# A change to a kernel

A Trainium2 kernel in raw Bass for eight cores. Each change is traced through the code before it is run; then its result is given, and at the end why.

## The inputs

From the reference program:

~~~python
kernel_name = 'mk_conv_preact_d2_conv_nhwc256_b5a441'
_drawn_inputs = setup_inputs
def setup_inputs(seed: int = 0):
    np.random.seed(seed)
    _w = jnp.asarray
    def _rec_inputs():
        import jax
        import jax.numpy as jnp
        _gk = jax.random.key(seed)
        x = -8.268e-05 + 0.9999 * jax.random.normal(jax.random.fold_in(_gk, 1), (16, 112, 112, 256), jnp.float32)
        return x
    x = _rec_inputs()
    def _L0_conv_setup():
        import jax, jax.numpy as jnp
        import numpy as np
        @jax.custom_vjp
        def ste_sign(x):
            return jnp.where(x >= 0, jnp.ones((), x.dtype), -jnp.ones((), x.dtype))
        def _ste_fwd(x):
            return (ste_sign(x), x)
        def _ste_bwd(x, g):
            return (g * (jnp.abs(x) <= 1).astype(g.dtype),)
        ste_sign.defvjp(_ste_fwd, _ste_bwd)
        key = jax.random.key(seed)
        k1, k2 = jax.random.split(key)
        x = jax.random.normal(k1, (16, 112, 112, 256), dtype=jnp.float32)
        kernel = jax.random.normal(k2, (3, 3, 256, 1), dtype=jnp.float32) * 0.1
        return {'x': x, 'kernel': kernel}
    _L0_conv_all = _L0_conv_setup()
    _L0_conv_in = {k: v for k, v in _L0_conv_all.items() if k in ('kernel', )}
    del _L0_conv_all
    def _L1_conv_setup():
        import jax, jax.numpy as jnp
        import numpy as np
        @jax.custom_vjp
        def ste_sign(x):
            return jnp.where(x >= 0, jnp.ones((), x.dtype), -jnp.ones((), x.dtype))
        def _ste_fwd(x):
            return (ste_sign(x), x)
        def _ste_bwd(x, g):
            return (g * (jnp.abs(x) <= 1).astype(g.dtype),)
        ste_sign.defvjp(_ste_fwd, _ste_bwd)
        key = jax.random.key(seed)
        k1, k2 = jax.random.split(key)
        x = jax.random.normal(k1, (16, 112, 112, 256), dtype=jnp.float32)
        kernel = jax.random.normal(k2, (3, 3, 256, 1), dtype=jnp.float32) * 0.1
        return {'x': x, 'kernel': kernel}
    _L1_conv_all = _L1_conv_setup()
    _L1_conv_in = {k: v for k, v in _L1_conv_all.items() if k in ('kernel', )}
    del _L1_conv_all
    return {
        "x": x,
        "L0_conv_kernel": _L0_conv_in["kernel"],
        "L1_conv_kernel": _L1_conv_in["kernel"],
    }
def setup_inputs(seed=0):
    import zlib
    import numpy as np
    out = dict(_drawn_inputs(seed))
    spreads = {}
    factors = {}
    for name, (base, spread) in spreads.items():
        noise = np.random.default_rng([zlib.crc32(name.encode()), seed]).standard_normal(out[name].shape)
        drawn = base * np.exp(spread * noise) if base else spread * noise
        out[name] = jnp.asarray(drawn.astype(out[name].dtype))
    for name, factor in factors.items():
        out[name] = (out[name] * factor).astype(out[name].dtype)
    return out
~~~

## The kernel

This version passes the check below.

~~~python
from contextlib import ExitStack
import numpy as np
import concourse.bass as bass
from concourse import mybir
from concourse.bass_utils import run_bass_kernel_spmd
ALU = mybir.AluOpType
ACT = mybir.ActivationFunctionType
F32 = mybir.dt.float32
BF16 = mybir.dt.bfloat16
FP8 = mybir.dt.float8e4
U32 = mybir.dt.uint32
BYTE = mybir.dt.uint8
NCORES = 8
N, H, W, C = 16, 112, 112, 256
GROUP = 8
CC = C // NCORES
GROUPS = CC // GROUP
ITEMS = GROUPS * N
LAYERS = 2
TAPS = 3
M = 128
PITCH = H + 1
BAND_ROW = TAPS * PITCH
LAYER_BANDS = GROUP * BAND_ROW
GROUP_BANDS = LAYERS * LAYER_BANDS
FIRST_BANDS = LAYER_BANDS + M - PITCH
REGION = GROUP_BANDS + M - PITCH + 1
ROW_W = M + REGION
BAND_RING = 2
COPIES = 28
PAIR = 2
PAIRS = ITEMS // PAIR
GROUP_PAIRS = N // PAIR
BUFFERS = 15
FETCHED = 8
SLOTS = 2
SLOT_PITCH = 256
MEAN1_AT = PAIR * W
MEANS0_AT = MEAN1_AT + PAIR
HALVES = 2
HALF = GROUP // HALVES
BANK_CHANNELS = 512 // SLOT_PITCH
LEAD = 4
PLACE_PAIR, STORE_ROWS_PAIR, LOAD_BANDS_PAIR = 0, 1, 3
WARM_UP = (56, 10, 4)
RING = 2
SUMS = 8
HALVED = 1
CONSTANTS = 10
FIRST_FILLS = 4
AVERAGERS = 2
GAPS = 3
DMA = 16
STEEP = 2.0 ** 120
def twice(half_word):
    return float(np.array([half_word << 16 | half_word], np.uint32).view(np.float32)[0])
def sign_conv_kernel(nc, x, k, out):
    band_rows = nc.dram_tensor("band_rows", [COPIES, GROUPS, ROW_W], BYTE, kind="Internal").ap()
    with ExitStack() as ctx:
        def sb(name, shape, dt):
            return ctx.enter_context(nc.sbuf_tensor(name, shape, dt))
        def sem(name):
            return ctx.enter_context(nc.semaphore(name))
        pairs = sb("pairs", [H, BUFFERS, GROUP, PAIR, W], F32)
        bands = sb("bands", [H + 1, BAND_RING, REGION], FP8)
        signs = [sb(f"signs{layer}", [H + 1, RING, GROUP, PAIR, W + 2], BF16) for layer in range(LAYERS)]
        unread = [sb(f"unread{layer}", [H, RING, GROUP, W], BF16) for layer in range(LAYERS)]
        pair_sums = sb("pair_sums", [H, SUMS, 2 * PAIR], F32)
        means = sb("means", [H, SLOTS, 2 * PAIR], F32)
        conv_sums = sb("conv_sums", [H, SUMS, PAIR], F32)
        compared = sb("compared", [H, GROUP, W], BF16)
        steep = sb("steep", [H, GROUP, W], BF16)
        averager = sb("averager", [H, H], F32)
        minus_averager = sb("minus_averager", [H, H], F32)
        idle = sb("idle", [H, M], BF16)
        probe = sb("probe", [H, 1], BF16)
        row_taps = sb("row_taps", [COPIES, GROUPS, GROUP, LAYERS, TAPS, TAPS], F32)
        rows = sb("rows", [COPIES, ROW_W], FP8)
        taps = sb("taps", [LAYERS * CC, TAPS, TAPS], F32)
        tap_sums = sb("tap_sums", [LAYERS * CC, 3, TAPS], F32)
        sum_rows = sb("sum_rows", [LAYERS * CC, BAND_ROW + 1], FP8)
        slots = ctx.enter_context(nc.psum_tensor("slots", [M, SLOTS, GROUP, SLOT_PITCH], F32))
        idle_set = sem("idle_set")
        rows_cleared = sem("rows_cleared")
        constants_set = sem("constants_set")
        first_ones_set = sem("first_ones_set")
        row_taps_loaded = sem("row_taps_loaded")
        row_taps_signed = sem("row_taps_signed")
        taps_placed = sem("taps_placed")
        taps_loaded = sem("taps_loaded")
        taps_signed = sem("taps_signed")
        tap_sums_ready = sem("tap_sums_ready")
        sum_rows_ready = sem("sum_rows_ready")
        rows_stored = sem("rows_stored")
        layer1_loaded = sem("layer1_loaded")
        bands_loaded = [sem(f"bands_loaded{g}") for g in range(GROUPS)]
        loaded = [sem(f"loaded{b}") for b in range(BUFFERS)]
        stored = [sem(f"stored{b}") for b in range(BUFFERS)]
        image_sum_ready = sem("image_sum_ready")
        conv_sum_ready = sem("conv_sum_ready")
        own_mean0_ready = sem("own_mean0_ready")
        totals_ready = sem("totals_ready")
        means_ready = sem("means_ready")
        means_taken = sem("means_taken")
        compared_ready = sem("compared_ready")
        steep_ready = sem("steep_ready")
        first_sign0_ready = sem("first_sign0_ready")
        sign0_ready = sem("sign0_ready")
        conv0_ready = sem("conv0_ready")
        sign1_ready = sem("sign1_ready")
        conv1_ready = sem("conv1_ready")
        added = sem("added")
        def pair(p):
            return pairs[:, p % BUFFERS, :, :, :]
        def item(i):
            return pairs[:, i // PAIR % BUFFERS, :, i % PAIR, :]
        def channels_of(half):
            return slice(half * HALF, (half + 1) * HALF)
        def slot_of(i):
            j = i % PAIR
            return slots[0:H, i // PAIR % SLOTS, :, j * W:(j + 1) * W]
        def means1_and_carried(p):
            return slots[0:H, p % SLOTS, 0, MEAN1_AT:MEANS0_AT + PAIR]
        def means1(p):
            return slots[0:H, p % SLOTS, 0, MEAN1_AT:MEANS0_AT]
        def minus_mean1(i):
            return means[:, i // PAIR % SLOTS, i % PAIR:i % PAIR + 1]
        def own_mean0(i):
            return slots[0:H, i // PAIR, i % PAIR * BANK_CHANNELS, MEANS0_AT:MEANS0_AT + 1]
        def minus_mean0(i):
            at = PAIR + i % PAIR
            return means[:, i // PAIR % SLOTS, at:at + 1]
        def image_sums(p):
            return pair_sums[:, (p - SLOTS) % SUMS, PAIR:2 * PAIR]
        def image_sum(i):
            return image_sums(i // PAIR)[:, i % PAIR:i % PAIR + 1]
        def sign_of(layer, i, channels):
            return signs[layer][0:H, i // PAIR % RING, channels, i % PAIR, 1:W + 1]
        def halved(p):
            return p >= PAIRS - HALVED
        def place_taps(g):
            row = rows[:, M:M + GROUP_BANDS].rearrange("r (l c d t) -> r l c d t", l=LAYERS, d=TAPS, t=PITCH)
            for dy in range(TAPS):
                nc.vector.tensor_scalar(row[:, :, :, :, TAPS - 1 - dy],
                                        row_taps[:, g, :, :, dy, :].rearrange("r c l d -> r l c d"),
                                        -4.0, None, ALU.mult, saturate=False).then_inc(taps_placed, 1)
        def load_bands(queue, g, first, end, signal):
            for h in range(0, H, COPIES):
                src = bass.AP(band_rows.tensor, g * ROW_W + M + 1 - h + first,
                              [[GROUPS * ROW_W - 1, COPIES], [1, end - first]])
                queue.dma_start(bands[h:h + COPIES, g % BAND_RING, first:end].bitcast(BYTE), src).then_inc(signal, DMA)
        def load_sums(queue, g):
            for layer in range(LAYERS):
                channel = layer * CC + g * GROUP
                where = bands[H:H + 1, g % BAND_RING, layer * LAYER_BANDS:(layer + 1) * LAYER_BANDS]
                queue.dma_start(where.bitcast(BYTE).rearrange("p (c t) -> p c t", c=GROUP),
                                sum_rows[channel:channel + GROUP, 0:BAND_ROW].bitcast(BYTE)
                                ).then_inc(bands_loaded[g], DMA)
        block = ctx.enter_context(nc.Block())
        @block.sync
        def _(sp):
            def load(p):
                if p >= BUFFERS:
                    sp.wait_ge(stored[p % BUFFERS], p // BUFFERS * DMA)
                sp.dma_start(pair(p), x[p]).then_inc(loaded[p % BUFFERS], DMA)
            def store(p, channels):
                sp.dma_start(out[p, :, channels, :, :], pair(p)[:, channels, :, :]).then_inc(stored[p % BUFFERS], DMA)
            def store_rows(g):
                sp.wait_ge(taps_placed, TAPS * (g + 1))
                sp.dma_start(band_rows[:, g, :], rows[:, :].bitcast(BYTE)).then_inc(rows_stored, DMA)
            sp.dma_start(row_taps[:, :, :, :, :, :].rearrange("r g c l a b -> r (g c l a b)"),
                         bass.AP(k.tensor, 0, [[0, COPIES], [1, CC * LAYERS * TAPS * TAPS]])
                         ).then_inc(row_taps_loaded, DMA)
            load(0)
            store_rows(0)
            load(1)
            sp.wait_ge(sum_rows_ready, 3)
            load_sums(sp, 0)
            sp.wait_ge(constants_set, GAPS)
            sp.wait_ge(rows_stored, DMA)
            load_bands(sp, 0, FIRST_BANDS, REGION - 1, layer1_loaded)
            for p in range(2, FETCHED):
                load(p)
            for p in range(PAIRS):
                if halved(p):
                    for half in range(HALVES):
                        sp.wait_ge(added, HALVES * p + half + 1)
                        store(p, channels_of(half))
                else:
                    sp.wait_ge(added, HALVES * (p + 1))
                    store(p, slice(0, GROUP))
                if p + FETCHED < PAIRS:
                    load(p + FETCHED)
                g = p // GROUP_PAIRS + 1
                if g < GROUPS and p % GROUP_PAIRS == STORE_ROWS_PAIR:
                    store_rows(g)
                if g < GROUPS and p % GROUP_PAIRS == LOAD_BANDS_PAIR:
                    sp.wait_ge(rows_stored, DMA * (g + 1))
                    if g >= BAND_RING:
                        sp.wait_ge(conv1_ready, HALVES * GROUP_PAIRS * (g - 1))
                    load_bands(sp, g, 0, REGION - 1, bands_loaded[g])
                    load_sums(sp, g)
            for b in range(BUFFERS):
                sp.wait_ge(stored[b], sum(HALVES if halved(p) else 1 for p in range(PAIRS) if p % BUFFERS == b) * DMA)
        @block.gpsimd
        def _(pool):
            mean = 1.0 / (H * W * GROUP)
            fills = [(averager[:, :], mean), (minus_averager[:, :], -mean),
                     (bands[96:H + 1, :, GROUP_BANDS:].bitcast(F32), 0.0),
                     (signs[0][96:H + 1, 1, :, :, :].bitcast(F32), twice(0xBF80))]
            fills += [(signs[1][96:H + 1, r, :, :, :].bitcast(F32), twice(0x3F80)) for r in range(RING)]
            fills += [(signs[layer][0:H, :, :, :, edge:edge + 1], beside)
                      for layer, beside in enumerate((-0.5, 0.5)) for edge in (0, W + 1)]
            for count, (where, value) in enumerate(fills):
                if count == FIRST_FILLS:
                    pool.wait_ge(taps_placed, TAPS)
                    pool.wait_ge(first_ones_set, 1)
                if count:
                    pool.wait_ge(constants_set, count)
                nc.gpsimd.memset(where, value).then_inc(constants_set, 1)
            def clip0(i):
                nc.gpsimd.tensor_scalar(sign_of(0, i, slice(0, GROUP)), (compared if i % PAIR else steep)[:, :, :],
                                        0.0, -1.0, ALU.min, ALU.max).then_inc(sign0_ready, 1)
            def total(p):
                pool.wait_ge(conv_sum_ready, PAIR * (p + 1))
                if p >= SUMS:
                    pool.wait_ge(means_ready, p - SUMS + 1)
                nc.gpsimd.tensor_tensor(pair_sums[:, p % SUMS, 0:PAIR], image_sums(p), conv_sums[:, p % SUMS, :],
                                        ALU.add).then_inc(totals_ready, 1)
            total(0)
            for p in range(PAIRS - 1):
                if p + SLOTS < PAIRS:
                    even, odd = (p + SLOTS) * PAIR, (p + SLOTS) * PAIR + 1
                    pool.wait_ge(means_taken, p + 1)
                    if p:
                        pool.wait_ge(sign0_ready, PAIR * p)
                    nc.gpsimd.tensor_scalar(steep[:, :, :], item(even), minus_mean0(even), STEEP,
                                            ALU.add, ALU.mult).then_inc(steep_ready, 1)
                    pool.wait_ge(conv0_ready, p + 1)
                    pool.wait_ge(steep_ready, p + 1)
                    clip0(even)
                    pool.wait_ge(compared_ready, p + 1)
                    clip0(odd)
                total(p + 1)
        @block.scalar
        def _(act):
            def sum_image(i):
                p = i // PAIR
                if i % PAIR == 0:
                    act.wait_ge(loaded[p % BUFFERS], (p // BUFFERS + 1) * DMA)
                if p >= SUMS:
                    act.wait_ge(totals_ready, p - SUMS + 1)
                if i >= RING:
                    act.wait_ge(image_sum_ready, i - RING + 1)
                nc.scalar.activation(unread[0][:, i % RING, :, :], item(i), ACT.Copy, scale=-1.0,
                                     accum_out=image_sum(i)).then_inc(image_sum_ready, 1)
            def sum_conv(i):
                p = i // PAIR
                act.wait_ge(conv0_ready, p + 1)
                if p >= SUMS:
                    act.wait_ge(totals_ready, p - SUMS + 1)
                if i >= RING:
                    act.wait_ge(conv_sum_ready, i - RING + 1)
                nc.scalar.activation(unread[1][:, i % RING, :, :], slot_of(i), ACT.Copy,
                                     accum_out=conv_sums[:, p % SUMS, i % PAIR:i % PAIR + 1]).then_inc(conv_sum_ready, 1)
            def compare(i):
                p = i // PAIR - SLOTS
                act.wait_ge(means_taken, p + 1)
                if p:
                    act.wait_ge(sign0_ready, PAIR * p)
                nc.scalar.activation(compared[:, :, :], item(i), ACT.Sign, bias=minus_mean0(i)).then_inc(compared_ready, 1)
            for layer in range(LAYERS):
                act.dma_start(taps[layer * CC:(layer + 1) * CC, :, :], k[:, layer, :, :]).then_inc(taps_loaded, DMA)
            act.wait_ge(idle_set, 1)
            nc.scalar.activation(probe[:, :], idle[:, 0:1], ACT.Sign)
            sum_image(0)
            act.wait_ge(constants_set, GAPS)
            act.wait_ge(rows_stored, DMA)
            load_bands(act, 0, 0, FIRST_BANDS, bands_loaded[0])
            summed = SLOTS * PAIR
            for i in range(1, summed):
                sum_image(i)
            for p in range(PAIRS):
                for j in range(PAIR):
                    sum_conv(p * PAIR + j)
                end = min(summed + 2 * PAIR, (p + 1 + LEAD) * PAIR, ITEMS)
                for i in range(summed, end):
                    sum_image(i)
                summed = end
                if p + SLOTS < PAIRS:
                    compare((p + SLOTS) * PAIR + 1)
        @block.vector
        def _(dve):
            nc.vector.memset(idle[:, :].bitcast(U32), 0).then_inc(idle_set, 1)
            nc.vector.memset(rows[:, :].bitcast(U32), 0).then_inc(rows_cleared, 1)
            dve.wait_ge(row_taps_loaded, DMA)
            nc.vector.tensor_scalar(row_taps[:, 0, :, :, :, :], row_taps[:, 0, :, :, :, :], 0.0, 0.5, ALU.is_ge, ALU.subtract
                                    ).then_inc(row_taps_signed, 1)
            dve.wait_ge(rows_cleared, 1)
            dve.wait_ge(row_taps_signed, 1)
            place_taps(0)
            nc.vector.memset(signs[0][96:H + 1, 0, :, :, :].bitcast(F32), twice(0xBF80)).then_inc(first_ones_set, 1)
            dve.wait_ge(taps_loaded, LAYERS * DMA)
            nc.vector.tensor_scalar(taps[:, :, :], taps[:, :, :], 0.0, 0.5,
                                    ALU.is_ge, ALU.subtract).then_inc(taps_signed, 1)
            dve.wait_ge(taps_signed, 1)
            upper, lower, whole = (tap_sums[:, s, :] for s in range(3))
            nc.vector.tensor_tensor(upper, taps[:, 0, :], taps[:, 1, :], ALU.add).then_inc(tap_sums_ready, 1)
            nc.vector.tensor_tensor(lower, taps[:, 1, :], taps[:, 2, :], ALU.add).then_inc(tap_sums_ready, 1)
            dve.wait_ge(tap_sums_ready, 2)
            nc.vector.tensor_tensor(whole, upper, taps[:, 2, :], ALU.add).then_inc(tap_sums_ready, 1)
            dve.wait_ge(tap_sums_ready, 3)
            sums = sum_rows[:, 0:BAND_ROW].rearrange("c (d t) -> c d t", d=TAPS)
            nc.vector.tensor_scalar(sums, whole.unsqueeze(2).broadcast_to([LAYERS * CC, TAPS, PITCH]),
                                    2.0, None, ALU.mult, saturate=False).then_inc(sum_rows_ready, 1)
            dve.wait_ge(sum_rows_ready, 1)
            nc.vector.tensor_scalar(sums[:, :, 0], lower, 2.0, None, ALU.mult,
                                    saturate=False).then_inc(sum_rows_ready, 1)
            nc.vector.tensor_scalar(sums[:, :, H - 1], upper, 2.0, None, ALU.mult,
                                    saturate=False).then_inc(sum_rows_ready, 1)
            nc.vector.tensor_scalar(row_taps[:, 1:, :, :, :, :], row_taps[:, 1:, :, :, :, :], 0.0, 0.5, ALU.is_ge, ALU.subtract
                                    ).then_inc(row_taps_signed, 1)
            dve.wait_ge(first_ones_set, 1)
            def sign0(i):
                dve.wait_ge(own_mean0_ready, i + 1)
                nc.vector.tensor_scalar(sign_of(0, i, slice(0, GROUP)), item(i), own_mean0(i), 1.0,
                                        ALU.is_ge, ALU.subtract).then_inc(first_sign0_ready, 1)
            def take_means(p):
                dve.wait_ge(means_ready, p + 1)
                if p + SLOTS < PAIRS:
                    nc.vector.tensor_copy(means[:, p % SLOTS, :], means1_and_carried(p)).then_inc(means_taken, 1)
                else:
                    nc.vector.tensor_copy(means[:, p % SLOTS, 0:PAIR], means1(p)).then_inc(means_taken, 1)
            def bit1(p, half):
                if p >= RING:
                    dve.wait_ge(conv1_ready, HALVES * (p - RING + 1))
                channels = channels_of(half)
                for i in range(p * PAIR, (p + 1) * PAIR):
                    nc.vector.scalar_tensor_tensor(sign_of(1, i, channels), slot_of(i)[:, channels, :], minus_mean1(i),
                                                   item(i)[:, channels, :], ALU.subtract, ALU.is_le).then_inc(sign1_ready, 1)
            def add(p, half):
                dve.wait_ge(conv1_ready, HALVES * p + half + 1)
                channels = channels_of(half)
                where = pair(p)[:, channels, :, :]
                taken = slots[0:H, p % SLOTS, channels, 0:PAIR * W].rearrange("h c (j w) -> h c j w", j=PAIR)
                nc.vector.tensor_tensor(where, where, taken, ALU.subtract).then_inc(added, 1)
            for i in range(SLOTS * PAIR):
                sign0(i)
            for p in range(PAIRS):
                take_means(p)
                dve.wait_ge(means_taken, p + 1)
                for half in range(HALVES):
                    bit1(p, half)
                for half in range(HALVES):
                    add(p, half)
                g = p // GROUP_PAIRS + 1
                if g < GROUPS and p % GROUP_PAIRS == PLACE_PAIR:
                    dve.wait_ge(row_taps_signed, 2)
                    dve.wait_ge(rows_stored, DMA * g)
                    place_taps(g)
        @block.tensor
        def _(pe):
            def warm_up(count):
                for _ in range(count):
                    nc.tensor.matmul(slots[:, SLOTS - 1, GROUP - 1, 0:M], idle[:, :], idle[:, :], start=True, stop=True,
                                     skip_group_check=True)
            def bring_own_mean0(i):
                pe.wait_ge(image_sum_ready, i + 1)
                nc.tensor.matmul(own_mean0(i), minus_averager[:, :], image_sum(i),
                                 start=True, stop=True, skip_group_check=True).then_inc(own_mean0_ready, 1)
            def bring_means(p):
                pe.wait_ge(totals_ready, p + 1)
                if p + SLOTS < PAIRS:
                    pe.wait_ge(image_sum_ready, (p + SLOTS + 1) * PAIR)
                    where, what = means1_and_carried(p), pair_sums[:, p % SUMS, :]
                else:
                    where, what = means1(p), pair_sums[:, p % SUMS, 0:PAIR]
                nc.tensor.matmul(where, averager[:, :], what,
                                 start=False, stop=True, skip_group_check=True).then_inc(means_ready, 1)
            def conv(layer, p, half, channels=None):
                g = p // GROUP_PAIRS
                channels = channels or range(half * HALF, (half + 1) * HALF)
                if layer == 1:
                    pe.wait_ge(sign1_ready, (HALVES * p + half + 1) * PAIR)
                elif p < SLOTS:
                    pe.wait_ge(first_sign0_ready, (p + 1) * PAIR)
                else:
                    pe.wait_ge(sign0_ready, (p - SLOTS + 1) * PAIR)
                    pe.wait_ge(added, HALVES * (p - SLOTS) + half + 1)
                if p == 0 and half == 0:
                    pe.wait_ge(constants_set, CONSTANTS)
                    if layer == 1:
                        pe.wait_ge(layer1_loaded, H // COPIES * DMA)
                if layer == 0 and p % GROUP_PAIRS == 0 and half == 0:
                    pe.wait_ge(bands_loaded[g], (H // COPIES + LAYERS) * DMA)
                for c in channels:
                    for dx in range(TAPS):
                        at = ((layer * GROUP + c) * TAPS + dx) * PITCH
                        last = nc.tensor.matmul(
                            slots[:, p % SLOTS, c, 0:PAIR * W], bands[:, g % BAND_RING, at:at + M],
                            signs[layer][:, p % RING, c, :, dx:dx + W],
                            start=(layer == 0 and c % BANK_CHANNELS == 0 and dx == 0),
                            stop=(layer == 1 and dx == TAPS - 1), skip_group_check=True)
                if layer == 1:
                    last.then_inc(conv1_ready, 1)
                elif channels.stop == GROUP:
                    last.then_inc(conv0_ready, 1)
            pe.wait_ge(idle_set, 1)
            warm_up(WARM_UP[0])
            pe.wait_ge(constants_set, AVERAGERS)
            bring_own_mean0(0)
            warm_up(WARM_UP[1])
            bring_own_mean0(1)
            warm_up(WARM_UP[2])
            conv(0, 0, 0)
            conv(0, 0, 1)
            bring_own_mean0(2)
            bring_own_mean0(3)
            conv(0, 1, 0)
            conv(0, 1, 1)
            bring_means(0)
            for p in range(PAIRS):
                conv(1, p, 0)
                conv(1, p, 1)
                if p + SLOTS < PAIRS:
                    conv(0, p + SLOTS, 0, range(0, BANK_CHANNELS))
                if p + 1 < PAIRS:
                    bring_means(p + 1)
                if p + SLOTS < PAIRS:
                    conv(0, p + SLOTS, 0, range(BANK_CHANNELS, HALF))
                    conv(0, p + SLOTS, 1)
def build_program():
    nc = bass.Bass("TRN2", target_bir_lowering=False)
    x = nc.dram_tensor("x", [PAIRS, H, GROUP, PAIR, W], F32, kind="ExternalInput").ap()
    k = nc.dram_tensor("k", [CC, LAYERS, TAPS, TAPS], F32, kind="ExternalInput").ap()
    out = nc.dram_tensor("out", [PAIRS, H, GROUP, PAIR, W], F32, kind="ExternalOutput").ap()
    sign_conv_kernel(nc, x, k, out)
    return nc
def kernel(x, L0_conv_kernel, L1_conv_kernel):
    x = np.asarray(x).reshape(N // PAIR, PAIR, H, W, NCORES, GROUPS, GROUP).transpose(4, 5, 0, 2, 6, 1, 3)
    x = np.ascontiguousarray(x).reshape(NCORES, PAIRS, H, GROUP, PAIR, W)
    k = np.stack([np.asarray(a).reshape(TAPS, TAPS, C).transpose(2, 0, 1)
                  for a in (L0_conv_kernel, L1_conv_kernel)], axis=1)
    in_maps = [{"x": x[c], "k": np.ascontiguousarray(k[c * CC:(c + 1) * CC])} for c in range(NCORES)]
    res = run_bass_kernel_spmd(build_program(), in_maps, core_ids=list(range(NCORES)))
    out = np.stack([res.results[c]["out"] for c in range(NCORES)])
    out = out.reshape(NCORES, GROUPS, N // PAIR, H, GROUP, PAIR, W).transpose(2, 5, 3, 6, 0, 1, 4)
    return np.ascontiguousarray(out).reshape(N, H, W, C)
~~~

## The check

Each version is built for the chip and then run in the instruction-level simulator with its race detector on. The run must end, and the outputs must be finite and agree with the reference within bounds. A version can fail by a data race, a semaphore race, a deadlock, NaN or inf, wrong values, a read of memory that it has not written, or a refusal by the build. The simulator fills memory that was never written with NaN and refuses most reads of bytes that still belong to an earlier tile. The race detector takes semaphore waits and drains, with what follows from them, as order. Queue order serves between TensorE's matmuls and transposes, except in the row-tile case below; on another engine it does not order a compute instruction's write after an earlier compute instruction's read, whatever the distance. It also counts as data races, when nothing orders them, two engines on one PSUM bank and 32-partition quadrant, reads included; two matmuls from different row tiles of one tiling mode into one bank and quadrant; and two Pool instructions in which different Q7 cores both read or both write the same 16 partitions, the cores being counted from each operand's start partition. A wait on an engine's compute instruction covers its earlier compute instructions. Most reads of SBUF or PSUM bytes last written under another tensor's name are refused, padding included.

## Change 1, to the kernel above

~~~diff
--- before.py
+++ after.py
@@ -42,10 +42,12 @@
 BANK_CHANNELS = 512 // SLOT_PITCH
 LEAD = 4
 PLACE_PAIR, STORE_ROWS_PAIR, LOAD_BANDS_PAIR = 0, 1, 3
-WARM_UP = (56, 10, 4)
+WARM_UP = (34, 9, 5, 5, 7)
+LAST_WARM_UP = 4
+WARM_W = 512
 RING = 2
 SUMS = 8
-HALVED = 1
+HALVED = 2
 CONSTANTS = 10
 FIRST_FILLS = 4
 AVERAGERS = 2
@@ -72,7 +74,7 @@
         steep = sb("steep", [H, GROUP, W], BF16)
         averager = sb("averager", [H, H], F32)
         minus_averager = sb("minus_averager", [H, H], F32)
-        idle = sb("idle", [H, M], BF16)
+        idle = sb("idle", [H, WARM_W], BF16)
         probe = sb("probe", [H, 1], BF16)
         row_taps = sb("row_taps", [COPIES, GROUPS, GROUP, LAYERS, TAPS, TAPS], F32)
         rows = sb("rows", [COPIES, ROW_W], FP8)
@@ -351,7 +353,9 @@
                 dve.wait_ge(means_taken, p + 1)
                 for half in range(HALVES):
                     bit1(p, half)
-                for half in range(HALVES):
+                if p == PAIRS - 1:
+                    add(p - 1, HALVES - 1)
+                for half in range(HALVES - 1 if p == PAIRS - 2 else HALVES):
                     add(p, half)
                 g = p // GROUP_PAIRS + 1
                 if g < GROUPS and p % GROUP_PAIRS == PLACE_PAIR:
@@ -362,8 +366,13 @@
         def _(pe):
             def warm_up(count):
                 for _ in range(count):
-                    nc.tensor.matmul(slots[:, SLOTS - 1, GROUP - 1, 0:M], idle[:, :], idle[:, :], start=True, stop=True,
-                                     skip_group_check=True)
+                    nc.tensor.matmul(slots[:, SLOTS - 1, GROUP - BANK_CHANNELS:GROUP, :].rearrange("m c w -> m (c w)"),
+                                     idle[:, 0:M], idle[:, :], start=True, stop=True, skip_group_check=True)
+            def keep_warm(slot, count):
+                for _ in range(count):
+                    nc.tensor.matmul(slots[:, slot, 0:BANK_CHANNELS, 0:PAIR * W], idle[:, 0:M],
+                                     idle[:, 0:BANK_CHANNELS * PAIR * W].rearrange("h (c w) -> h c w", c=BANK_CHANNELS),
+                                     start=False, stop=True, skip_group_check=True)
             def bring_own_mean0(i):
                 pe.wait_ge(image_sum_ready, i + 1)
                 nc.tensor.matmul(own_mean0(i), minus_averager[:, :], image_sum(i),
@@ -416,8 +425,10 @@
             conv(0, 0, 1)
             bring_own_mean0(2)
             bring_own_mean0(3)
+            warm_up(WARM_UP[3])
             conv(0, 1, 0)
             conv(0, 1, 1)
+            keep_warm(1, WARM_UP[4])
             bring_means(0)
             for p in range(PAIRS):
                 conv(1, p, 0)
@@ -426,6 +437,9 @@
                     conv(0, p + SLOTS, 0, range(0, BANK_CHANNELS))
                 if p + 1 < PAIRS:
                     bring_means(p + 1)
+                if p == PAIRS - 2:
+                    pe.wait_ge(added, HALVES * p + 1)
+                    keep_warm(p % SLOTS, LAST_WARM_UP)
                 if p + SLOTS < PAIRS:
                     conv(0, p + SLOTS, 0, range(BANK_CHANNELS, HALF))
                     conv(0, p + SLOTS, 1)
~~~

### Trace

**Step 1. The hunks, in order.**
- Constants: `WARM_UP` becomes five counts, `LAST_WARM_UP = 4` and `WARM_W = 512` are new, and `HALVED` goes from 1 to 2. The last changes `halved(p)`, hence the `sp` stores and the `stored[b]` totals.
- `idle` widens from 128 to 512 BF16 columns.
- `vector`: add(30,1) moves behind the bit1 calls of pair 31. This touches `added`, slot 0 and `pair(30)`.
- `warm_up` now writes 512 columns of slot 1, channels 6 and 7. `keep_warm` is new and writes channels 0 and 1 of a given slot with `start=False`.
- `warm_up(WARM_UP[3])` is added before conv(0,1,0), and `keep_warm(1, 7)` before bring_means(0).
- At p = 30, PE waits on `added` and runs `keep_warm(0, 4)`.

**Step 2. Sizes and operands.** PAIRS = 4*16/2 = 32. `slots` takes 2*8*256*4 = 16 KiB per partition, which is all eight banks. Slot 0 holds banks 0 to 3 and slot 1 holds banks 4 to 7, two channels to a bank. Slice `slots[:, 1, 6:8, :]` is contiguous, so `(c w)` gives 512 fp32, exactly bank 7. The moving operand `idle[:, :]` is [112, 512] and the stationary one is [112, 128], both legal. For `keep_warm` the output is [128, 2, 224] with channel pitch 256, all in one bank. Its moving operand is 448 columns viewed as [112, 2, 224], so the shapes agree. Does `idle` hold written bytes throughout? `memset(idle[:, :].bitcast(U32), 0)` covers all 512 columns, and PE waits `idle_set`. The growth is 768 bytes. The largest tensor, `pairs`, is 107520 bytes and the total is about 154 KB, far from the limit.

**Step 3. Warm-up in bank 7.** Could a wider `start=True` matmul erase something live? The own means lie at column 226 of channels 0 and 2, so in banks 0 and 1 (slot 0) and 4 and 5 (slot 1). None is in bank 7. During `warm_up(WARM_UP[3])`, vector may run sign0(2) or sign0(3), reading banks 4 and 5, and scalar may run sum_conv(0) or sum_conv(1), reading banks 0 to 3. Nobody reads bank 7 until sum_conv(2), after `conv0_ready` 2. Later conv(0,1,1) reaches c = 6 with `start` true at dx = 0, which clears the bank's bits. Channel 6 is overwritten, and then channel 7 finds clear bits. The warm-up leaves no trace in the result.

**Step 4. keep_warm(1, 7), the values.** It comes after conv(0,1,0) and conv(0,1,1). Channel 0 at dx = 0 cleared bank 4's bits and set columns 0 to 223. Channel 1 then set its own 224 columns. The zeros are therefore added onto written sums, on all 128 partitions, since conv also has M = 128. Does it set the bits at columns 224 to 227, where bring_means(1) relies on an overwrite? The slice is `0:PAIR * W` in each channel, so columns 224 to 255 stay clear, and the old own mean at 226 is still overwritten. `stop=True` in mid-group is harmless: the Trainium skill's PSUM page says setting the last flag has no observable effect, and the group check is skipped.

**Step 5. keep_warm(1, 7), the order.** The suspicious part: conv(0,1,1) has already raised `conv0_ready` to 2, and sum_conv(2) on scalar waits, of PE's signals, only on that before reading bank 4. Is anything else in front of it? The scalar loop at p = 0 runs sum_conv(0), sum_conv(1), then sum_image for i = 4 to 7 (end = min(8, 10, 64)), then compare(5). That call executes `act.wait_ge(means_taken, p + 1)` with p = 0, so it waits for 1. `means_taken` 1 comes from take_means(0) on vector, which waits `means_ready` 1. That increment belongs to bring_means(0), which PE issues after all seven matmuls, and TensorE matmuls finish in program order. Hence sum_conv(2) starts only after keep_warm has ended. The branch is taken because 0 + SLOTS < 32.

Vector is the other possible reader of bank 4. Its sign0(2) read is covered by conv(0,1,0)'s wait `first_sign0_ready` 4, and its next access, take_means(1), needs `means_ready` 2. Both sides are ordered.

**Step 6. Could the new matmuls delay into a cycle?** `keep_warm(1, 7)` has no wait. The new PE wait at p = 30 is `added` >= 61. Earlier pairs 0 to 29 yield 60. Vector at p = 30 needs `means_ready` 31, from bring_means(30), issued in PE iteration 29. It then runs bit1(30,0) and bit1(30,1), which need `conv1_ready` 58. Then add(30,0) needs `conv1_ready` 61, from conv(1,30,0), issued before the wait. So 61 arrives.

PE also passes bring_means(31) first, which needs `totals_ready` 32. Pool's total(31) needs `conv_sum_ready` 64, and sum_conv(62) and sum_conv(63) need `conv0_ready` 32, from conv(0,31,1). PE issued that at p = 29, and its `added` wait is 2*29+2 = 60, met before vector enters p = 30. No cycle appears.

**Step 7. keep_warm(0, 4), conflicts.** It writes bank 0. add(30,0) reads banks 0 and 1 and has completed at `added` 61, which also covers bit1(30) and take_means(30). Remaining slot 0 reader: add(30,1), channels 4 to 7, banks 2 and 3, different banks. Scalar's reads of slot 0, sum_conv(60) and sum_conv(61), precede total(30), hence bring_means(30). take_means(31) reads bank 4. No one reads slot 0's channels 0 and 1 afterwards, so values are not at stake.

**Step 8. The moved add.** The sequence on vector becomes add(30,0) = 61, take_means(31), bit1(31,0), bit1(31,1), add(30,1) = 62, add(31,0) = 63, add(31,1) = 64. Does bit1(31) miss an order that the old adds supplied? For the ring slot of `signs[1]` it waits `conv1_ready` 60 itself. take_means(31) overwrites `means[:, 1]` after `means_ready` 32, behind conv(1,30,1), whose wait for `sign1_ready` 124 covers bit1(29), so the earlier readers are done.

The write of `pair(30)` channels 4 to 7 follows bit1(30,1)'s read through `conv1_ready` 62 and `sign1_ready` 124. conv(1,31,0) waits `sign1_ready` 126, which bit1(31,0) supplies without needing the delayed add. While add(30,1) reads banks 2 and 3, PE can write only slot 1 or bank 0.

**Step 9. Stores.** `halved` is true for 30 and 31. The waits are 61, 62, 63, 64, matching the halves in increment order. The store of channels 0 to 3 of pair 30 may run beside add(30,1), which writes channels 4 to 7 only, so the bytes are disjoint. Final totals: b = 0 holds pairs 0, 15, 30, so 1+1+2 = 4. b = 1 holds 1, 16, 31, again 4. Both equal the increments issued. load(30) waits 2*16 on `stored[0]`, and the two new increments are issued only later. No wait sees an ambiguous count.

**Step 10. Weighing.** No fault was found. The riskiest new access is the write of bank 4 by `keep_warm(1, WARM_UP[4])`, after the signal that releases scalar's reads. It is closed by `act.wait_ge(means_taken, p + 1)` in compare(5), which stands before sum_conv(2). The last keep_warm is closed by `pe.wait_ge(added, HALVES * p + 1)`. The forecast is that the version passes.

Verdict before the run: it passes the check (chance of passing: 94 in 100).

### Result

The version passed the check. It also gave the right result on a Trainium2 chip.

## Why change 1 passed

A near version read memory that it had not written, or went out of bounds:

~~~text
RuntimeError: Attempt to read data for psum tensor slots (id: 1) accessed memory that's partially uninitialized
~~~

From that version to this one:

~~~diff
--- before.py
+++ after.py
@@ -371,6 +371,7 @@
             def keep_warm(slot, count):
                 for _ in range(count):
-                    nc.tensor.matmul(slots[:, slot, 0:BANK_CHANNELS, :].rearrange("m c w -> m (c w)"),
-                                     idle[:, 0:M], idle[:, :], start=False, stop=True, skip_group_check=True)
+                    nc.tensor.matmul(slots[:, slot, 0:BANK_CHANNELS, 0:PAIR * W], idle[:, 0:M],
+                                     idle[:, 0:BANK_CHANNELS * PAIR * W].rearrange("h (c w) -> h c w", c=BANK_CHANNELS),
+                                     start=False, stop=True, skip_group_check=True)
             def bring_own_mean0(i):
                 pe.wait_ge(image_sum_ready, i + 1)
~~~

The break could most easily come in `keep_warm`, which adds zeros into live bank 4 between conv(0,1,1) and `bring_means(0)`. Its output `slots[:, slot, 0:BANK_CHANNELS, 0:PAIR * W]` names columns 0 to 223 of channels 0 and 1, exactly those that conv(0,1,0) has written on 128 partitions. By the PSUM skill page, `start=False` adds where the bit is set, so `idle`'s zeros change nothing.

The near version named all 512 columns, adding columns 224 to 255 of both channels. conv(0,1,0) had cleared the bank's bits and never writes those; apart from own mean 2 at column 226 of channel 0, on partitions 0 to 111, no line had written them. The message reports a read of partly uninitialized `slots`. It does not name the instruction; likely it is `keep_warm(0, LAST_WARM_UP)` at p = 30. `bring_means` also uses `start=False` on unwritten columns and passes, so likely the bits decide: by the page `bring_means(30)`, with 112 output partitions, set those of columns 224 and 225 of bank 0 on partitions 112 to 127 too, which nothing had written. On a chip, the page's rule gives an overwrite with zeros where the bits are clear, as in columns 224 to 255 of bank 4; not run.

Order also holds. sum_conv(2) follows compare(5), whose `act.wait_ge(means_taken, p + 1)` leads back through take_means(0) to `bring_means(0)`, issued after the seven matmuls. At the tail, `pe.wait_ge(added, HALVES * p + 1)` waits for 61, so add(30,0) has finished with bank 0.

The trace in hindsight. Step 4 decided the values: it limits the write to columns 0 to 223 of each channel, where the bits are set, and keeps 224 to 227 clear for `bring_means(1)`. It did not raise the unwritten columns as a read hazard, though its column count closes that too. Step 5 decided the order through `means_taken`. Recounted: `added` 60 after pair 29 and 61 after add(30,0), `sign1_ready` 124 and 126, and totals of 4 for `stored[0]` and `stored[1]` all hold. The pass agrees with steps 6 to 9 on the tail wait, the moved add and the split stores; the chip result was right as well. No step rested on left-out lines.

To carry over. When a dummy matmul with `start=False` is added into a live PSUM bank, check that its output names only columns the open group has already written, on every partition it names, and that every other engine's read of that bank is ordered around it.
